# A change to a kernel

A Trainium2 kernel in Tile for eight cores. Each change is traced through the code before it is run; then its result is given, and at the end why.

## The inputs

From the reference program:

~~~python
kernel_name = 'mk_flamingo_gated_d1_seqx_r4_d9c9ec'
~~~

The reference program's inputs, by name, type and shape, before any split over the cores:

~~~text
x: bfloat16 [4, 512, 512]
ctx_1024: bfloat16 [4, 512, 256]
g_xattn: bfloat16 [1]
g_ffn: bfloat16 [1]
L0_xattn_Wq: bfloat16 [128, 256]
L0_xattn_bq: bfloat16 [128]
L0_xattn_Wk: bfloat16 [128, 256]
L0_xattn_bk: bfloat16 [128]
L0_ffn_Wr: bfloat16 [64, 512]
L0_ffn_router_bias: bfloat16 [64]
L0_ffn_affinity: bfloat16 [64, 4]
L0_ffn_te_W1: bfloat16 [256, 512]
L0_ffn_te_b1: bfloat16 [256]
L0_ffn_te_W2: bfloat16 [4, 256]
L0_ffn_te_b2: bfloat16 [4]
L0_ffn_Wg: bfloat16 [64, 512, 128]
L0_ffn_Wu: bfloat16 [64, 512, 128]
L0_ffn_Wd: bfloat16 [64, 128, 512]
L0_ffn_Sg: bfloat16 [2, 512, 512]
L0_ffn_Su: bfloat16 [2, 512, 512]
L0_ffn_Sd: bfloat16 [2, 512, 512]
~~~

## The kernel

This version passes the check below.

~~~python
import numpy as np
import concourse.bass as bass
from concourse import mybir
from concourse.libnrt import (
    PhysicalAddress,
    get_dma_mask_from_physical,
    logical_to_physical_core_id,
)
from concourse.kernels.custom_comms.operand import DstId, remote_transfer
from concourse.masks import make_identity
dt = mybir.dt
BF, FH, F32 = dt.bfloat16, dt.float16, dt.float32
ACT = mybir.ActivationFunctionType
ALU = mybir.AluOpType
AX = mybir.AxisListType
ENG = mybir.EngineType
NT = 4
P = 128
EL = 32
CAP = 24
NG = 8
GE = 4
NX = 4
XPOS = 8
LV = -(-P // CAP) - 1
EDGES = (0, 256, 384, 512)
NQ = len(EDGES) - 1
def input_shard_spec():
    b = ("core_a", "core_b")
    return {
        "x": (b, None, None),
        "ctx_1024": (b, None, None),
        "L0_ffn_Wg": ("hbm", None, None),
        "L0_ffn_Wu": ("hbm", None, None),
        "L0_ffn_Wd": ("hbm", None, None),
        "L0_ffn_Sg": ("hbm", None, None),
        "L0_ffn_Su": ("hbm", None, None),
        "L0_ffn_Sd": ("hbm", None, None),
    }
def kernel(tc, ins, outs):
    nc = tc.nc
    with (
        tc.sbuf_pool(name="keep", bufs=1) as keep,
        tc.psum_pool(name="ps", bufs=1) as ps,
        tc.manual_schedule(engines={ENG.PE, ENG.DVE, ENG.Activation}),
    ):
        body(tc, nc, ins, outs[0], keep, ps)
def body(tc, nc, ins, out, keep, ps):
    I = {k.replace("L0_xattn_", "").replace("L0_ffn_", ""): v for k, v in ins.items()}
    sync, act, pool, dve, pe = nc.sync, nc.scalar, nc.gpsimd, nc.vector, nc.tensor
    mid_cm = tc.sbuf_pool(name="mid", bufs=1)
    mid = mid_cm.__enter__()
    attn_cm = tc.sbuf_pool(name="attn", bufs=1)
    ap = attn_cm.__enter__()
    def PT(shape, dtype, tag):
        return ps.tile(shape, dtype, name=tag, tag=tag, bufs=4 if tag == "acc" else 2)
    def pbc(a, n=P):
        return a.partition_broadcast(n)
    def row(a):
        return a.rearrange("(o n) -> o n", o=1)
    idb = keep.tile([P, P], BF, name="idb")
    make_identity(nc, idb[:])
    idh = keep.tile([P, P], FH, name="idh")
    make_identity(nc, idh[:])
    ctx_sb = ap.tile([P, NT, 256], BF, name="ctx_sb")
    wq_sb = ap.tile([P, 256], BF, name="wq_sb")
    wk_sb = ap.tile([P, 256], BF, name="wk_sb")
    x_sb = ap.tile([P, NT, 512], BF, name="x_sb")
    act.dma_start(out=wq_sb[:], in_=I["Wq"][:, :])
    act.dma_start(out=wk_sb[:], in_=I["Wk"][:, :])
    for t in range(0, NT, 2):
        sync.dma_start(out=ctx_sb[:, t:t + 2], in_=I["ctx_1024"][0, t * P:t * P + 256, :].rearrange("(t p) c -> p t c", p=P))
    for t in range(0, NT, 2):
        sync.dma_start(out=x_sb[:, t:t + 2], in_=I["x"][0, t * P:t * P + 256, :].rearrange("(t p) c -> p t c", p=P))
    warm = keep.tile([P, 1], F32, name="warm")
    dve.memset(warm[:], 0.0)
    act.activation(out=warm[:], in_=warm[:], func=ACT.Exp)
    zero = ap.tile([P, 512], BF, name="zero")
    dve.memset(zero[:], 0.0)
    def keep_warm(n, tag="acc"):
        pz = PT([P, 512], F32, tag)
        for _ in range(n):
            pe.matmul(pz[:], lhsT=zero[:, :P], rhs=zero[:], start=True, stop=True)
    keep_warm(5)
    bqk = ap.tile([P, 2], BF, name="bqk")
    act.dma_start(out=bqk[:, 0:1], in_=I["bq"][:].rearrange("(p o) -> p o", o=1))
    act.dma_start(out=bqk[:, 1:2], in_=I["bk"][:].rearrange("(p o) -> p o", o=1))
    w1_sb = ap.tile([P, 2, 512], BF, name="w1_sb")
    w2_sb = ap.tile([4, 256], BF, name="w2_sb")
    b1_sb = ap.tile([1, 256], BF, name="b1_sb")
    b2_sb = ap.tile([1, 4], BF, name="b2_sb")
    g2 = keep.tile([P, 2], BF, name="g2")
    sync.dma_start(out=g2[:, 0:1], in_=pbc(I["g_xattn"][:]))
    sync.dma_start(out=g2[:, 1:2], in_=pbc(I["g_ffn"][:]))
    sync.dma_start(out=w1_sb[:], in_=I["te_W1"][:, :].rearrange("(c p) d -> p c d", p=P))
    sync.dma_start(out=w2_sb[:], in_=I["te_W2"][:, :])
    sync.dma_start(out=b1_sb[:], in_=row(I["te_b1"][:]))
    sync.dma_start(out=b2_sb[:], in_=row(I["te_b2"][:]))
    mhalf = keep.tile([P, NT], F32, name="mhalf")
    pool.memset(mhalf[:], -0.5)
    h = (pool.partition_id()) % 2
    wr_sb = ap.tile([64, 512], BF, name="wr_sb")
    rb_sb = ap.tile([P, 64], BF, name="rb_sb")
    af_sb = ap.tile([P, 64, 4], BF, name="af_sb")
    for i, off in ((0, h * 32), (1, 32 - h * 32)):
        pool.dma_start(out=wr_sb[i * 32:(i + 1) * 32, :], in_=I["Wr"][bass.ds(off, 32), :])
        pool.dma_start(out=rb_sb[:, i * 32:(i + 1) * 32], in_=pbc(I["router_bias"][bass.ds(off, 32)]))
        pool.dma_start(out=af_sb[:, i * 32:(i + 1) * 32, :], in_=pbc(I["affinity"][bass.ds(off, 32), :]))
    sg_sb = keep.tile([P, 4, 512], BF, name="sg_sb")
    su_sb = keep.tile([P, 4, 512], BF, name="su_sb")
    sd_sb = keep.tile([P, 4, 512], BF, name="sd_sb", tag="sd")
    sync.dma_start(out=sg_sb[:], in_=I["Sg"][0, :, :].rearrange("(p k) f -> p k f", k=4))
    sync.dma_start(out=su_sb[:], in_=I["Su"][0, :, :].rearrange("(p k) f -> p k f", k=4))
    wg_all = keep.tile([P, EL, 4, 128], BF, name="wg_all")
    wu_all = keep.tile([P, EL, 4, 128], BF, name="wu_all")
    wd_all = keep.tile([P, EL, 512], BF, name="wd_all")
    for g in range(NG):
        es = slice(g * GE, (g + 1) * GE)
        sync.dma_start(out=wg_all[:, es], in_=I["Wg"][es, :, :].rearrange("e (p k) f -> p e k f", k=4))
        sync.dma_start(out=wu_all[:, es], in_=I["Wu"][es, :, :].rearrange("e (p k) f -> p e k f", k=4))
        sync.dma_start(out=wd_all[:, es], in_=I["Wd"][es, :, :].rearrange("e f d -> f e d"))
        if g == 0:
            sync.dma_start(out=sd_sb[:], in_=I["Sd"][0, :, :].rearrange("(j p) d -> p j d", p=P))
    ups = keep.tile([P, P], FH, name="ups")
    pool.memset(ups[:], 1.0)
    pool.affine_select(out=ups[:], in_=ups[:], compare_op=ALU.is_gt, fill=0.0, base=0,
                       pattern=[[1, P]], channel_multiplier=-1)
    one1 = keep.tile([P, P], FH, name="one1")
    pool.memset(one1[:], 1.0)
    avg = keep.tile([P, 1], FH, name="avg")
    pool.memset(avg[:], 1.0 / 512)
    ctab = np.zeros((P, 32 + 32 + LV + NX + 40 + NX * EL), np.float32)
    ctab[:, :32] = np.where(np.arange(32) < CAP, np.arange(1, 33), -1.0)
    ctab[:, 32:64] = np.arange(32)
    ctab[:, 64:64 + LV] = CAP * np.arange(1, LV + 1)
    ctab[:, 64 + LV:64 + LV + NX] = np.arange(1, NX + 1)
    ctab[:, 64 + LV + NX:104 + LV + NX] = NX * np.arange(40)
    ctab[:, 104 + LV + NX:] = (np.arange(EL) * EL ** np.arange(NX)[:, None]).reshape(-1)
    iota_t = nc.inline_tensor(ctab)
    consts = keep.tile([P, ctab.shape[1]], F32, name="consts")
    pool.dma_start(out=consts[:], in_=iota_t[:, :])
    iota = consts[:, 0:32]
    eidx = consts[:, 32:64]
    lvls = consts[:, 64:64 + LV]
    xidx = consts[:, 64 + LV:64 + LV + NX]
    rnds = consts[:, 64 + LV + NX:104 + LV + NX]
    epack = consts[:, 104 + LV + NX:].rearrange("p (x e) -> p x e", x=NX)
    flat = keep.tile([P, NT, 512], FH, name="flat")
    flatT = keep.tile([P, 4, 512], FH, name="flatT", tag="fT")
    x1h = keep.tile([P, NT, 512], FH, name="x1h")
    tg = keep.tile([P, 2], F32, name="tg")
    wsel = keep.tile([P, NT, EL], F32, name="wsel")
    pos1 = keep.tile([P, NT, EL], F32, name="pos1")
    cumf = keep.tile([P, LV, EL], F32, name="cumf")
    rbase = keep.tile([P, 1], F32, name="rbase")
    nr_i = keep.tile([1, 1], dt.int32, name="nr_i")
    hsh = keep.tile([P, 4, 512], BF, name="hsh", tag="hsh")
    ctxT = ap.tile([P, 2, 512], BF, name="ctxT")
    wqT = ap.tile([P, 2, P], BF, name="wqT")
    wkT = ap.tile([P, 2, P], BF, name="wkT")
    qT = ap.tile([P, 512], F32, name="qT")
    kT = ap.tile([P, 512], F32, name="kT")
    bqkf = ap.tile([P, 2], F32, name="bqkf")
    pw = PT([P, 4, P], BF, "w")
    for c in range(2):
        pe.transpose(pw[:, c, :], wq_sb[:, c * P:(c + 1) * P], idb[:])
    for c in range(2):
        pe.transpose(pw[:, 2 + c, :], wk_sb[:, c * P:(c + 1) * P], idb[:])
    pcs = []
    for c in range(2):
        pc = PT([P, 4, P], BF, "gu")
        for t in range(NT):
            pe.transpose(pc[:, t, :], ctx_sb[:, t, c * P:(c + 1) * P], idb[:])
        pcs.append(pc)
    act.copy(out=wqT[:], in_=pw[:, 0:2, :])
    dve.tensor_copy(out=wkT[:], in_=pw[:, 2:4, :])
    act.copy(out=ctxT[:, 0, :], in_=pcs[0][:].rearrange("p t f -> p (t f)"))
    dve.tensor_copy(out=ctxT[:, 1, :], in_=pcs[1][:].rearrange("p t f -> p (t f)"))
    dve.tensor_copy(out=bqkf[:], in_=bqk[:])
    xln = ap.tile([P, NT, 512], FH, name="xln")
    mv = ap.tile([P, NT, 2], F32, name="mv")
    def ln1_stats(t):
        st = ap.tile([P, 6], F32, name=f"st{t}")
        dve.bn_stats(out=st[:], in_=x_sb[:, t, :])
        dve.bn_aggr(out=mv[:, t, :], in_=st[:])
    pq = PT([P, 512], F32, "w")
    pk = PT([P, 512], F32, "gu")
    for c in range(2):
        pe.matmul(pk[:], lhsT=wkT[:, c, :], rhs=ctxT[:, c, :], start=c == 0, stop=c == 1)
    for c in range(2):
        pe.matmul(pq[:], lhsT=wqT[:, c, :], rhs=ctxT[:, c, :], start=c == 0, stop=c == 1)
    ln1_stats(0)
    act.activation(out=kT[:, 256:], in_=pk[:, 256:], func=ACT.Identity, bias=bqkf[:, 1:2])
    dve.tensor_scalar(out=kT[:, :256], in0=pk[:, :256], scalar1=bqkf[:, 1:2], scalar2=None, op0=ALU.add)
    act.activation(out=qT[:, :256], in_=pq[:, :256], func=ACT.Identity, bias=bqkf[:, 0:1])
    dve.tensor_scalar(out=qT[:, 256:], in0=pq[:, 256:], scalar1=bqkf[:, 0:1], scalar2=None, op0=ALU.add)
    act.activation(out=tg[:], in_=g2[:], func=ACT.Tanh)
    en = []
    for m in range(NT):
        p_ = PT([P, 512], F32, "acc")
        pe.matmul(p_[:], lhsT=qT[:, m * P:(m + 1) * P], rhs=kT[:], start=True, stop=True)
        en.append(p_)
    rs1_ = ap.tile([P, NT], F32, name="rs1_")
    ve1 = ap.tile([P, NT], F32, name="ve1")
    def ln1_rstd(a, b):
        pool.tensor_scalar(out=ve1[:, a:b], in0=mv[:, a:b, 1], scalar1=1e-5, scalar2=None, op0=ALU.add)
        pool.tensor_tensor(out=rs1_[:, a:b], in0=ve1[:, a:b], in1=mhalf[:, a:b], op=ALU.pow)
    def ln1_apply(t):
        dve.tensor_scalar(out=xln[:, t, :], in0=x_sb[:, t, :], scalar1=mv[:, t, 0:1], scalar2=rs1_[:, t:t + 1],
                          op0=ALU.subtract, op1=ALU.mult)
    attT = ap.tile([P, 4, 512], FH, name="attT")
    xlnT = ap.tile([P, 4, 512], FH, name="xlnT")
    nm = ap.tile([P, NT], F32, name="nm")
    zs = ap.tile([P, NT], F32, name="zs")
    rz = ap.tile([P, NT], F32, name="rz")
    prs, p16s = [], []
    def soft_max(m):
        dve.tensor_reduce(out=nm[:, m:m + 1], in_=en[m][:], axis=AX.X, op=ALU.max, negate=True)
        pr = ap.tile([P, 512], F32, name="pr", tag="pr", bufs=2)
        act.activation(out=pr[:], in_=en[m][:], func=ACT.Exp, bias=nm[:, m:m + 1], accum_out=zs[:, m:m + 1])
        prs.append(pr)
    def soft_scale(m):
        dve.reciprocal(out=rz[:, m:m + 1], in_=zs[:, m:m + 1])
        p16 = ap.tile([P, 512], FH, name="p16", tag="p16", bufs=2)
        dve.tensor_scalar(out=p16[:], in0=prs[m][:], scalar1=rz[:, m:m + 1], scalar2=None, op0=ALU.mult)
        px = PT([P, 4, P], FH, "w")
        for n in range(4):
            pe.transpose(px[:, n, :], p16[:, n * P:(n + 1) * P], idh[:])
        (act.copy if m != 2 else dve.tensor_copy)(out=attT[:, :, m * P:(m + 1) * P], in_=px[:])
    wrT = ap.tile([P, 4, 64], BF, name="wrT")
    w2T = ap.tile([P, 2, 4], BF, name="w2T")
    w1T = ap.tile([P, 4, 2, P], BF, name="w1T")
    def tr_w1(c):
        pw = PT([P, 4, P], BF, "gu")
        for k in range(4):
            pe.transpose(pw[:, k, :], w1_sb[:, c, k::4], idb[:])
        return lambda: act.copy(out=w1T[:, :, c, :], in_=pw[:])
    def tr_wr():
        pw = PT([P, 4, 64], BF, "gu")
        for k in range(4):
            pe.transpose(pw[:, k, :], wr_sb[:, k::4], idb[:64, :64])
        act.copy(out=wrT[:], in_=pw[:])
        pw = PT([P, 2, 4], BF, "gu")
        for c in range(2):
            pe.transpose(pw[:, c, :], w2_sb[:, c * P:(c + 1) * P], idb[:4, :4])
        act.copy(out=w2T[:], in_=pw[:])
    def xln_tr(k, eng):
        px = PT([P, 4, P], FH, "gu")
        for t in range(NT):
            pe.transpose(px[:, t, :], xln[:, t, k * P:(k + 1) * P], idh[:])
        eng(out=xlnT[:, k, :], in_=px[:].rearrange("p t f -> p (t f)"))
    ev0 = tr_w1(0)
    ev1 = tr_w1(1)
    ln1_stats(1)
    ln1_rstd(0, 2)
    soft_max(0)
    soft_max(1)
    ev0()
    ln1_stats(2)
    soft_scale(0)
    soft_max(2)
    ev1()
    ln1_stats(3)
    ln1_rstd(2, 4)
    soft_scale(1)
    soft_max(3)
    ln1_apply(0)
    ln1_apply(1)
    soft_scale(2)
    ln1_apply(2)
    ln1_apply(3)
    soft_scale(3)
    xln_tr(0, dve.tensor_copy)
    xln_tr(1, act.copy)
    xln_tr(2, dve.tensor_copy)
    xln_tr(3, act.copy)
    tr_wr()
    xm = [PT([P, 512], F32, "acc") for _ in range(NT)]
    for t in range(NT):
        for n in range(4):
            pe.matmul(xm[t][:, :256], lhsT=xlnT[:, n, t * P:(t + 1) * P], rhs=attT[:, n, :256], start=n == 0, stop=n == 3)
    act.activation(out=warm[:], in_=warm[:], func=ACT.Gelu)
    x1 = ap.tile([P, NT, 512], F32, name="x1")
    sx = ap.tile([P, NT, 4], F32, name="sx")
    pmean = PT([P, 4], F32, "gu")
    for t in range(NT):
        for n in range(4):
            pe.matmul(xm[t][:, 256:], lhsT=xlnT[:, n, t * P:(t + 1) * P], rhs=attT[:, n, 256:], start=n == 0, stop=n == 3)
    def x1_sum(t):
        pm = xm[t]
        dve.scalar_tensor_tensor(out=x1[:, t, :], in0=pm[:], scalar=tg[:, 0:1], in1=x_sb[:, t, :],
                                 op0=ALU.mult, op1=ALU.add, accum_out=sx[:, t, 0:1])
        dve.tensor_scalar(out=sx[:, t, 1:2], in0=sx[:, t, 0:1], scalar1=-1.0 / 512, scalar2=None, op0=ALU.mult)
        sq = ap.tile([P, 512], F32, name="sq", tag="sq", bufs=1)
        act.activation(out=sq[:], in_=x1[:, t, :], func=ACT.Square, bias=sx[:, t, 1:2], accum_out=sx[:, t, 2:3])
        pool.tensor_scalar(out=sx[:, t, 2:3], in0=sx[:, t, 2:3], scalar1=1.0 / 512, scalar2=1e-5, op0=ALU.mult, op1=ALU.add)
        pool.tensor_tensor(out=sx[:, t, 3:4], in0=sx[:, t, 2:3], in1=mhalf[:, 0:1], op=ALU.pow)
    def x1_norm(t):
        dve.tensor_scalar(out=flat[:, t, :], in0=x1[:, t, :], scalar1=sx[:, t, 1:2], scalar2=sx[:, t, 3:4],
                          op0=ALU.add, op1=ALU.mult)
        for k in range(4):
            pe.matmul(pmean[:, k:k + 1], lhsT=flat[:, t, k::4], rhs=avg[:], start=t == 0 and k == 0,
                      stop=t == NT - 1 and k == 3, skip_group_check=True)
        px = PT([P, 4, P], FH, "w")
        for k in range(4):
            pe.transpose(px[:, k, :], flat[:, t, k::4], idh[:])
        return px
    def x1_tr(t, px):
        (act.copy if t < 3 else dve.tensor_copy)(out=flatT[:, :, t * P:(t + 1) * P], in_=px[:])
    dve.memset(pmean[:], 0.0)
    keep_warm(6, "gu")
    x1_sum(0)
    x1_sum(1)
    x1_sum(2)
    px0 = x1_norm(0)
    x1_sum(3)
    x1_tr(0, px0)
    px1 = x1_norm(1)
    x1_tr(1, px1)
    px2 = x1_norm(2)
    x1_tr(2, px2)
    px3 = x1_norm(3)
    meanT = ap.tile([P, 4], FH, name="meanT")
    dve.tensor_copy(out=meanT[:], in_=pmean[:])
    ph1 = PT([P, 2], F32, "gu")
    for c in range(2):
        for k in range(4):
            pe.matmul(ph1[:, c:c + 1], lhsT=w1T[:, k, c, :], rhs=meanT[:, k:k + 1], start=k == 0, stop=False)
        pe.matmul(ph1[:, c:c + 1], lhsT=b1_sb[0:1, c * P:(c + 1) * P], rhs=one1[0:1, 0:1], start=False, stop=True)
    h1 = ap.tile([P, 2], FH, name="h1")
    act.activation(out=h1[:], in_=ph1[:], func=ACT.Gelu)
    x1_tr(3, px3)
    afh = ap.tile([P, 64, 4], F32, name="afh")
    pool.tensor_scalar(out=afh[:], in0=af_sb[:], scalar1=0.5, scalar2=None, op0=ALU.mult)
    plg = PT([P, NT, 64], F32, "acc")
    for t in range(NT):
        for k in range(4):
            pe.matmul(plg[:, t, :], lhsT=flatT[:, k, t * P:(t + 1) * P], rhs=wrT[:, k, :], start=k == 0, stop=k == 3)
    ptl = PT([P, 4], F32, "gu")
    for c in range(2):
        pe.matmul(ptl[:], lhsT=h1[:, c:c + 1].to_broadcast([P, P]), rhs=w2T[:, c, :], start=c == 0, stop=False)
    pe.matmul(ptl[:], lhsT=one1[0:1, :], rhs=b2_sb[0:1, :], start=False, stop=True)
    sh_ps = {}
    def shared_mm(j, which, tag):
        w_ = (sg_sb, su_sb)[which]
        p_ = PT([P, 512], F32, tag)
        for k in range(4):
            pe.matmul(p_[:], lhsT=w_[:, k, j * P:(j + 1) * P], rhs=flatT[:, k, :], start=k == 0, stop=k == 3)
        sh_ps[j, which] = p_
    def shared_act(j):
        sl = mid.tile([P, 512], F32, name="sls", tag="sls", bufs=1)
        act.activation(out=sl[:], in_=sh_ps[j, 0][:], func=ACT.Silu)
        dve.scalar_tensor_tensor(out=hsh[:, j, :], in0=sl[:], scalar=tg[:, 1:2], in1=sh_ps[j, 1][:],
                                 op0=ALU.mult, op1=ALU.mult)
    shared_mm(0, 0, "acc")
    shared_mm(0, 1, "acc")
    tnm = ap.tile([P, 1], F32, name="tnm")
    dve.tensor_reduce(out=tnm[:], in_=ptl[:], axis=AX.X, op=ALU.max, negate=True)
    te = ap.tile([P, 4], F32, name="te")
    tz = ap.tile([P, 1], F32, name="tz")
    act.activation(out=te[:], in_=ptl[:], func=ACT.Exp, bias=tnm[:], accum_out=tz[:])
    for t in range(NT):
        act.mul(out=x1h[:, t, :], in_=x1[:, t, :], mul=0.5)
    rbf = mid.tile([P, 64], F32, name="rbf")
    pool.tensor_copy(out=rbf[:], in_=rb_sb[:])
    dom = mid.tile([P, 64], F32, name="dom")
    domt = mid.tile([P, 64, 4], F32, name="domt")
    dve.tensor_tensor(out=domt[:], in0=afh[:], in1=te[:].unsqueeze(1).broadcast_to([P, 64, 4]), op=ALU.mult)
    trz = mid.tile([P, 1], F32, name="trz")
    dve.reciprocal(out=trz[:], in_=tz[:])
    dve.tensor_reduce(out=dom[:], in_=domt[:], axis=AX.X, op=ALU.add)
    domb = ap.tile([P, 64], F32, name="domb")
    dve.scalar_tensor_tensor(out=domb[:], in0=dom[:], scalar=trz[:], in1=rb_sb[:], op0=ALU.mult, op1=ALU.add)
    se = mid.tile([P, NT, 64], F32, name="se")
    dve.tensor_tensor(out=se[:], in0=plg[:], in1=domb[:].unsqueeze(1).broadcast_to([P, NT, 64]), op=ALU.add)
    lg = mid.tile([P, NT, 64], F32, name="lg")
    pool.tensor_tensor(out=lg[:], in0=se[:], in1=rbf[:].unsqueeze(1).broadcast_to([P, NT, 64]), op=ALU.subtract)
    t8 = mid.tile([P, NT, 8], F32, name="t8")
    for t in range(NT):
        dve.max(out=t8[:, t, :], in_=se[:, t, :])
    mloc = mid.tile([P, NT, EL], FH, name="mloc")
    dve.tensor_tensor(out=mloc[:], in0=se[:, :, :EL], in1=t8[:, :, 3:4].broadcast_to([P, NT, EL]), op=ALU.is_ge)
    ppos = PT([P, NT, EL], F32, "gu")
    pe.matmul(ppos[:], lhsT=ups[:], rhs=mloc[:], start=True, stop=True)
    lmx = mid.tile([P, NT], F32, name="lmx")
    dve.tensor_reduce(out=lmx[:], in_=lg[:], axis=AX.X, op=ALU.max, negate=True)
    mk = mid.tile([P, NT, 64], FH, name="mk")
    dve.tensor_tensor(out=mk[:], in0=se[:], in1=t8[:, :, 3:4].broadcast_to([P, NT, 64]), op=ALU.is_ge)
    dve.scalar_tensor_tensor(out=pos1[:], in0=ppos[:], scalar=1.0, in1=mloc[:], op0=ALU.add, op1=ALU.mult)
    def make_sel(pos, eng):
        s = keep.tile([P, GE, NT, 32], FH, name="sel", tag="sel", bufs=3)
        eng.tensor_tensor(
            out=s[:],
            in0=pos.rearrange("p t e -> p e t").unsqueeze(3).broadcast_to([P, GE, NT, 32]),
            in1=iota.unsqueeze(1).unsqueeze(1).broadcast_to([P, GE, NT, 32]),
            op=ALU.is_equal)
        return s
    sel0 = make_sel(pos1[:, :, 0:GE], dve)
    pcnt = PT([P, NT, EL], F32, "gu")
    pe.matmul(pcnt[:], lhsT=one1[:], rhs=mloc[:], start=True, stop=True)
    shared_mm(1, 0, "acc")
    ee = mid.tile([P, NT, 64], F32, name="ee")
    s2 = mid.tile([P, NT], F32, name="s2")
    em = mid.tile([P, NT, 64], F32, name="em")
    s1 = mid.tile([P, NT], F32, name="s1")
    rs1 = mid.tile([P, NT], F32, name="rs1")
    ce = mid.tile([P, EL], F32, name="ce")
    def w_logits():
        for t in range(NT):
            act.activation(out=ee[:, t, :], in_=lg[:, t, :], func=ACT.Exp, bias=lmx[:, t:t + 1],
                           accum_out=s2[:, t:t + 1])
        pool.tensor_tensor(out=em[:], in0=ee[:], in1=mk[:], op=ALU.mult)
    def w_weights():
        dve.tensor_reduce(out=s1[:], in_=em[:], axis=AX.X, op=ALU.add)
        dve.scalar_tensor_tensor(out=s1[:], in0=s2[:], scalar=1e-8, in1=s1[:], op0=ALU.mult, op1=ALU.add)
        dve.reciprocal(out=rs1[:], in_=s1[:])
        dve.tensor_scalar(out=rs1[:], in0=rs1[:], scalar1=tg[:, 1:2], scalar2=None, op0=ALU.mult)
        pool.tensor_tensor(out=wsel[:], in0=em[:, :, :EL], in1=rs1[:].unsqueeze(2).broadcast_to([P, NT, EL]), op=ALU.mult)
    def x_count():
        dve.tensor_reduce(out=ce[:], in_=pcnt[:].rearrange("p t e -> p e t"), axis=AX.X, op=ALU.max)
    def x_list():
        fl = mid.tile([P, LV, EL], F32, name="fl")
        dve.tensor_tensor(out=fl[:], in0=ce[:].unsqueeze(1).broadcast_to([P, LV, EL]),
                          in1=lvls.unsqueeze(2).broadcast_to([P, LV, EL]), op=ALU.is_gt)
        cu = mid.tile([P, LV, EL], F32, name="cu")
        f2 = fl[:].rearrange("p j e -> p (j e)")
        dve.tensor_tensor_scan(out=cu[:].rearrange("p j e -> p (j e)"), data0=f2, data1=f2, initial=0.0,
                               op0=ALU.add, op1=ALU.max)
        pool.tensor_tensor(out=cumf[:], in0=cu[:], in1=fl[:], op=ALU.mult)
        nrf = mid.tile([P, 40], F32, name="nrf")
        dve.tensor_scalar(out=nrf[:], in0=rnds, scalar1=cu[:, LV - 1, EL - 1:EL], scalar2=None, op0=ALU.is_lt)
        nrs = mid.tile([1, 1], F32, name="nrs")
        dve.tensor_reduce(out=nrs[:], in_=nrf[0:1, :], axis=AX.X, op=ALU.add)
        dve.tensor_copy(out=nr_i[:], in_=nrs[:])
        pool.memset(rbase[:], 0.0)
    attn_cm.__exit__(None, None, None)
    with tc.sbuf_pool(name="moe", bufs=1) as mp:
        rx = [mp.tile([P, 7, NT, EDGES[q + 1] - EDGES[q]], BF, name=f"rx{q}") for q in range(NQ)]
        packs = {}
        def packed(kind, n):
            shape, dtype = ([GE, NT, 32], BF) if kind == "hb" else ([GE, P], FH)
            if n == "f" or n >= 6:
                if kind not in packs:
                    tag = "hsh" if kind == "hb" else "sd"
                    packs[kind] = keep.tile([P, 4] + shape, dtype, name=f"{kind}p", tag=tag)
                    if kind == "hb":
                        pool.memset(packs[kind][:, :, :, :, CAP:], 0.0)
                return packs[kind][:, 3 if n == 'f' else n - 6]
            t_ = (mid if n < 2 else mp).tile([P] + shape, dtype, name=f"{kind}{n}")
            if kind == "hb":
                pool.memset(t_[:, :, :, CAP:], 0.0)
            return t_[:]
        def shared_down(t):
            pe.matmul(acc[t][:], lhsT=idh[:], rhs=x1h[:, t, :], start=True, stop=False, skip_group_check=True)
            for j in range(4):
                pe.matmul(acc[t][:], lhsT=hsh[:, j, t * P:(t + 1) * P], rhs=sd_sb[:, j, :],
                          start=False, stop=False, skip_group_check=True)
        class Group:
            def __init__(self, n, pos, wts, weights, sel=None, eng=None):
                self.hb = packed("hb", n)
                self.ST = packed("ST", n)
                self.weights = weights
                self.wts = wts
                self.sel = sel if sel is not None else make_sel(pos, eng or dve)
                self.XT = mid.tile([P, 4, GE, NT, CAP], FH, name="XT", tag="XT", bufs=2)
            def gather(self, k):
                px = PT([P, GE, NT, CAP], F32, "w")
                for t in range(NT):
                    pe.matmul(px[:, :, t, :], lhsT=flat[:, t, k::4], rhs=self.sel[:, :, t, :CAP],
                              start=True, stop=True)
                (dve.tensor_copy if k > 1 else act.copy)(
                    out=self.XT[:, k].rearrange("p e t s -> p (e t s)"), in_=px[:].rearrange("p e t s -> p (e t s)"))
            def gu_start(self):
                self.pgu = [PT([P, GE, NT * CAP], F32, "gu") for _ in range(2)]
            def gu_mm(self, q, e):
                w_ = self.weights(e)[q]
                for k in range(4):
                    pe.matmul(self.pgu[q][:, e], lhsT=w_[:, k, :],
                              rhs=self.XT[:, k, e].rearrange("p t s -> p (t s)"), start=k == 0, stop=k == 3)
            def gu_silu(self):
                self.sl = mid.tile([P, GE, NT * CAP], F32, name="sl", tag="sl", bufs=1)
                act.activation(out=self.sl[:], in_=self.pgu[0][:], func=ACT.Silu)
            def gu_mul(self):
                dve.tensor_tensor(out=self.hb[:, :, :, :CAP],
                                  in0=self.sl[:].rearrange("p e (t s) -> p e t s", t=NT),
                                  in1=self.pgu[1][:].rearrange("p e (t s) -> p e t s", t=NT), op=ALU.mult)
            def y_start(self, lo, hi):
                self.lo, self.hi, self.w = lo, hi, hi - lo
                self.Y = mp.tile([P, GE, self.w], BF, name="Y", tag="Y", bufs=6)
            def y(self, e0, tag="w", eng=0):
                n = 512 // self.w
                py = PT([P, n, self.w], F32, tag)
                for i in range(n):
                    pe.matmul(py[:, i], lhsT=self.hb[:, e0 + i].rearrange("p t s -> p (t s)"),
                              rhs=self.weights(e0 + i)[2][:, self.lo:self.hi], start=True, stop=True)
                (act.copy if eng else dve.tensor_copy)(out=self.Y[:, e0:e0 + n, :], in_=py[:])
            def make_selw(self):
                self.selw = mid.tile([P, GE, NT, 32], FH, name="selw", tag="selw", bufs=2)
                self.selw_inst = pool.tensor_tensor(
                    out=self.selw[:], in0=self.sel[:],
                    in1=self.wts.rearrange("p t e -> p e t").unsqueeze(3).broadcast_to([P, GE, NT, 32]),
                    op=ALU.mult)
            def st(self):
                pst = PT([P, GE, P], FH, "w")
                for e in range(GE):
                    pe.transpose(pst[:, e, :], self.selw[:, e].rearrange("p t s -> p (t s)"), idh[:])
                act.copy(out=self.ST, in_=pst[:])
            def combine(self, lo, hi, last=False):
                for e in range(GE):
                    for t in range(NT):
                        r = slice(t * 32, t * 32 + 32)
                        pe.matmul(acc[t][:, lo:hi], lhsT=self.ST[r, e, :], rhs=self.Y[r, e, lo - self.lo:hi - self.lo],
                                  start=False, stop=last and e == GE - 1,
                                  tile_position=(t * 32, 0), skip_group_check=True)
        def base_group(g, sel=None, eng=None):
            es = slice(g * GE, g * GE + GE)
            return Group(g, pos1[:, :, es], wsel[:, :, es],
                         lambda e: (wg_all[:, g * GE + e], wu_all[:, g * GE + e], wd_all[:, g * GE + e, :]), sel, eng)
        def extra_list():
            cr = mp.tile([P, LV, EL], F32, name="cr")
            pool.tensor_scalar(out=cr[:], in0=cumf[:], scalar1=rbase[:], scalar2=None, op0=ALU.subtract)
            oh = mp.tile([P, NX, LV, EL], FH, name="oh")
            dve.tensor_tensor(out=oh[:], in0=cr[:].unsqueeze(1).broadcast_to([P, NX, LV, EL]),
                              in1=xidx.unsqueeze(2).unsqueeze(3).broadcast_to([P, NX, LV, EL]), op=ALU.is_equal)
            ohe = mp.tile([P, NX, EL], F32, name="ohe")
            dve.tensor_reduce(out=ohe[:], in_=oh[:].rearrange("p x j e -> p x e j"), axis=AX.X, op=ALU.add)
            pool.tensor_tensor(out=oh[:], in0=oh[:],
                               in1=lvls.unsqueeze(1).unsqueeze(3).broadcast_to([P, NX, LV, EL]), op=ALU.mult)
            bx = mp.tile([P, NX], F32, name="bx")
            tmp = mp.tile([P, NX, EL], F32, name="tmpe")
            pool.tensor_tensor(out=tmp[:], in0=ohe[:], in1=epack, op=ALU.mult)
            big = mp.tile([P, NT, NX, EL], FH, name="big")
            bigw = mp.tile([P, NT, NX, EL], FH, name="bigw")
            for t in range(NT):
                pool.tensor_tensor(out=big[:, t], in0=ohe[:], in1=pos1[:, t].unsqueeze(1).broadcast_to([P, NX, EL]), op=ALU.mult)
                pool.tensor_tensor(out=bigw[:, t], in0=ohe[:], in1=wsel[:, t].unsqueeze(1).broadcast_to([P, NX, EL]), op=ALU.mult)
            pool.tensor_scalar(out=rbase[:], in0=rbase[:], scalar1=float(NX), scalar2=None, op0=ALU.add)
            return oh, bx, tmp, big, bigw
        def extra_weights(lst, at):
            oh, bx, tmp, big, bigw = lst
            ex = mp.tile([1, 1], dt.int32, name="ex")
            exf = mp.tile([1, 1], F32, name="exf")
            dve.tensor_reduce(out=exf[:], in_=tmp[0:1].rearrange("p x e -> p (x e)"), axis=AX.X, op=ALU.add)
            dve.tensor_copy(out=ex[:], in_=exf[:])
            ids = nc.values_load(ex[0:1, 0:1], engines=[ENG.SP], min_val=0, max_val=EL ** NX - 1)
            xg, xu, xd = [(wg_all, wu_all)[w_][:, j * GE:(j + 1) * GE] for w_, j in ((0, at), (1, at), (0, at + 2))]
            xd = xd.rearrange("p e k f -> p e (k f)")
            for i in range(NX):
                d = bass.ds((ids // EL ** i) % EL, 1)
                sync.dma_start(out=xg[:, i:i + 1], in_=I["Wg"][d, :, :].rearrange("e (p k) f -> p e k f", k=4))
                sync.dma_start(out=xu[:, i:i + 1], in_=I["Wu"][d, :, :].rearrange("e (p k) f -> p e k f", k=4))
                sync.dma_start(out=xd[:, i:i + 1], in_=I["Wd"][d, :, :].rearrange("e f d -> f e d"))
            return lambda e: (xg[:, e], xu[:, e], xd[:, e])
        def extra_slots(lst):
            oh, bx, tmp, big, bigw = lst
            dve.tensor_reduce(out=bx[:], in_=oh[:].rearrange("p x j e -> p x (j e)"), axis=AX.X, op=ALU.add)
            px_ = mp.tile([P, NT, NX], F32, name="posx")
            wx_ = mp.tile([P, NT, NX], F32, name="wx")
            dve.tensor_reduce(out=px_[:], in_=big[:], axis=AX.X, op=ALU.add)
            dve.tensor_reduce(out=wx_[:], in_=bigw[:], axis=AX.X, op=ALU.add)
            dve.tensor_tensor(out=px_[:], in0=px_[:], in1=bx[:].unsqueeze(1).broadcast_to([P, NT, NX]), op=ALU.subtract)
            return px_[:], wx_[:]
        def extra_group(n, slots, weights):
            return Group(n, *slots, weights)
        def steps(g, nxt, prv, ahead=None, st=None):
            if prv is not None:
                prv.y_start(0, EDGES[1])
            def nxt_gather(k):
                if nxt is not None:
                    nxt.gather(k)
            g.gu_start()
            g.gu_mm(0, 0)
            nxt_gather(0)
            g.gu_mm(0, 1)
            nxt_gather(1)
            g.gu_mm(0, 2)
            if prv is not None:
                prv.y(0, eng=0)
            g.gu_mm(0, 3)
            g.gu_silu()
            nxt_gather(2)
            if ahead is not None:
                ahead()
            g.gu_mm(1, 0)
            if prv is not None:
                prv.y(2, eng=1)
            g.gu_mm(1, 1)
            nxt_gather(3)
            g.gu_mm(1, 2)
            if st is not None:
                st.st()
            g.gu_mm(1, 3)
            g.gu_mul()
        order = list(range(XPOS)) + ["x"] + list(range(XPOS, NG))
        groups = [base_group(0, sel0)]
        w_logits()
        groups[0].gather(0)
        groups[0].gather(1)
        x_count()
        groups[0].gather(2)
        groups[0].gather(3)
        act.activation(out=warm[:], in_=warm[:], func=ACT.Silu)
        shared_mm(1, 1, "acc")
        done = []
        clear = [(q, r) for q in range(NQ) for r in range(7)]
        groups.append(base_group(1))
        def make_next(n):
            def make():
                if n + 2 <= NG:
                    o = order[n + 2]
                    groups.append(extra_group(NG, slots, xw) if o == "x" else base_group(o))
            return make
        for n in range(NG + 1):
            nxt = groups[n + 1] if n + 1 <= NG else None
            prv = groups[n - 1] if n else None
            late = groups[n] if n > 5 else prv
            if n:
                late.make_selw()
            if n == 5:
                groups[5].make_selw()
            steps(groups[n], nxt, prv, make_next(n), st=late)
            if n == 0:
                w_weights()
            if n == 5:
                groups[5].st()
            if 1 <= n <= 4:
                shared_act(n - 1)
            if n in (2, 3):
                for which in range(2):
                    shared_mm(n, which, "acc")
            if n == 1:
                x_list()
            if n == 2:
                lst = extra_list()
            if n == 4:
                xw = extra_weights(lst, 0)
            if n == 5:
                slots = extra_slots(lst)
                acc = [PT([P, 512], F32, "acc") for _ in range(NT)]
                for t in range(NT):
                    shared_down(t)
                nr = nc.values_load(nr_i[0:1, 0:1], min_val=0, max_val=40)
            if n == NG - 1:
                tc.mark_branch_hint_location("more", hint="LikelyTaken")
            if n > 3:
                with tc.issue_after(late.selw_inst.ins):
                    for q, r in clear[:6]:
                        pool.memset(rx[q][:, r], 0.0)
                clear = clear[6:]
            if n:
                done.append(prv)
            if n > 4:
                for d in done[:2]:
                    d.combine(0, EDGES[1])
                done = done[2:]
        assert not clear
        last = groups[-1]
        last.y_start(0, EDGES[1])
        last.y(0, "w", 0)
        last.y(2, "w", 1)
        with tc.If(nr > 1, preferred_fallthrough_block=True, label="more"):
            with tc.For_i(1, nr):
                fallback(extra_list, extra_weights, extra_slots, extra_group, steps)
        pball = keep.tile([P, NT * 512], BF, name="pball", tag="fT")
        pb = [pball[:, NT * EDGES[q]:NT * EDGES[q + 1]].rearrange("p (t d) -> p t d", t=NT) for q in range(NQ)]
        def evac_piece(q, both=True):
            lo, hi = EDGES[q], EDGES[q + 1]
            for t in range(NT):
                (act.copy if t % 2 or not both else dve.tensor_copy)(out=pb[q][:, t, :], in_=acc[t][:, lo:hi])
        def send_piece(cc, q):
            for arm in tc.SwitchCoreId([ENG.Pool], n=256):
                rank = arm.logical % 8
                first = arm.logical - rank
                def phys(lg_):
                    return logical_to_physical_core_id(lg_ % 128, arm.node_id_4, trn_type="TRN2")
                root = phys(first)
                pa = PhysicalAddress.from_phys(root)
                if rank:
                    cc.remote_dma_fused([remote_transfer(
                        dst_ids=[DstId(rid=pa.rid, pnc=pa.pnc)],
                        dma_engine_mask=get_dma_mask_from_physical(arm.pa.phys, root),
                        remote_sem=cc.sems[q].sem,
                        src=pb[q].rearrange("p t d -> p (t d)"),
                        dst=rx[q][:, rank - 1].rearrange("p t d -> p (t d)"))])
                else:
                    n = sum(bin(get_dma_mask_from_physical(phys(first + r), root)).count("1") for r in range(1, 8))
                    cc.wait_entry_barrier(synchronizes=[rx[q][:]])
                    cc.wait_inc(cc.sems[q], n, acquire=[rx[q][:]])
                    if q == 0:
                        for b in (2, 3):
                            sum_first(pool, b)
        def sum_first(eng, b):
            a0 = pb[0] if b == 0 else rx[0][:, 2 * b - 1]
            eng.tensor_tensor(out=rx[0][:, 2 * b], in0=a0, in1=rx[0][:, 2 * b], op=ALU.add)
        def finish_first():
            for b in range(4):
                if b < 2:
                    sum_first(dve, b)
                dst = rx[0][:, 2 * b]
                sync.dma_start(out=out[b, :, :EDGES[1]].rearrange("(t p) d -> p t d", p=P), in_=dst)
        def finish_rest():
            dsts = [pb[0]] + [rx[0][:, 2 * b - 1] for b in range(1, 4)]
            for q in range(1, NQ):
                lo, hi = EDGES[q] - EDGES[1], EDGES[q + 1] - EDGES[1]
                for b in range(4):
                    a0 = pb[q] if b == 0 else rx[q][:, 2 * b - 1]
                    dve.tensor_tensor(out=dsts[b][:, :, lo:hi], in0=a0, in1=rx[q][:, 2 * b], op=ALU.add)
                    if q == NQ - 1:
                        (sync, act)[b % 2].dma_start(out=out[b, :, EDGES[1]:].rearrange("(t p) d -> p t d", p=P), in_=dsts[b])
        def y_rest(gs):
            for i, g in enumerate(gs):
                g.y_start(EDGES[1], 512)
                for j in range(2):
                    g.y(2 * j, ("w", "gu")[i % 2], j)
        done.append(last)
        with tc.collective(replica_groups=[list(range(8))], shared_outs=[r[:] for r in rx], sems=NQ) as cc:
            y_rest(groups[:2])
            for d in done:
                d.combine(0, EDGES[1], last=d is last)
            evac_piece(0)
            send_piece(cc, 0)
            y_rest(groups[2:5])
            for g in groups[:5]:
                g.combine(EDGES[1], 512)
            y_rest(groups[5:7])
            y_rest(groups[7:])
            finish_first()
            for q in range(1, NQ):
                for g in groups[5:]:
                    g.combine(EDGES[q], EDGES[q + 1], last=g is last)
                evac_piece(q)
                send_piece(cc, q)
            finish_rest()
    mid_cm.__exit__(None, None, None)
def fallback(extra_list, extra_weights, extra_slots, extra_group, steps):
    lst = extra_list()
    xw = extra_weights(lst, 1)
    xg = extra_group("f", extra_slots(lst), xw)
    for k in range(4):
        xg.gather(k)
    steps(xg, None, None)
    xg.make_selw()
    xg.st()
    for lo, hi in ((0, 256), (256, 512)):
        xg.y_start(lo, hi)
        for e0 in (0, 2):
            xg.y(e0)
        xg.combine(lo, hi)
~~~

## The check

Each version is built for the chip and then run in the instruction-level simulator with its race detector on. The run must end, and the outputs must be finite and agree with the reference within bounds. A version can fail by a data race, a semaphore race, a deadlock, NaN or inf, wrong values, a read of memory that it has not written, or a refusal by the build. The simulator fills memory that was never written with NaN and refuses most reads of bytes that still belong to an earlier tile. Tile gives a tile its slot at its first write; tiles of one tag take their slots in the order in which the code first writes them, while other ready work may be reordered; a deadlock over slots is found when the kernel is built.

## Change 1, to the kernel above

~~~diff
--- before.py
+++ after.py
@@ -676,12 +676,16 @@
                 root = phys(first)
                 pa = PhysicalAddress.from_phys(root)
                 if rank:
+                    mask = get_dma_mask_from_physical(arm.pa.phys, root)
                     cc.remote_dma_fused([remote_transfer(
                         dst_ids=[DstId(rid=pa.rid, pnc=pa.pnc)],
-                        dma_engine_mask=get_dma_mask_from_physical(arm.pa.phys, root),
+                        dma_engine_mask=mask,
                         remote_sem=cc.sems[q].sem,
                         src=pb[q].rearrange("p t d -> p (t d)"),
-                        dst=rx[q][:, rank - 1].rearrange("p t d -> p (t d)"))])
+                        dst=rx[q][:, rank - 1].rearrange("p t d -> p (t d)"))], local_sem=cc.sems[NQ + q])
+                    for j in range(NQ if q == NQ - 1 else 0):
+                        cc.wait_inc(cc.sems[NQ + j], bin(mask).count("1"), acquire_for_writing=[pb[j]],
+                                    block_collective=True)
                 else:
                     n = sum(bin(get_dma_mask_from_physical(phys(first + r), root)).count("1") for r in range(1, 8))
                     cc.wait_entry_barrier(synchronizes=[rx[q][:]])
@@ -693,11 +697,11 @@
             a0 = pb[0] if b == 0 else rx[0][:, 2 * b - 1]
             eng.tensor_tensor(out=rx[0][:, 2 * b], in0=a0, in1=rx[0][:, 2 * b], op=ALU.add)
         def finish_first():
-            for b in range(4):
-                if b < 2:
-                    sum_first(dve, b)
-                dst = rx[0][:, 2 * b]
-                sync.dma_start(out=out[b, :, :EDGES[1]].rearrange("(t p) d -> p t d", p=P), in_=dst)
+            for b in range(2):
+                sum_first(dve, b)
+            for arm in tc.SwitchCoreId([ENG.SP], n=256):
+                for b in range(4 if arm.logical % 8 == 0 else 0):
+                    sync.dma_start(out=out[b, :, :EDGES[1]].rearrange("(t p) d -> p t d", p=P), in_=rx[0][:, 2 * b])
         def finish_rest():
             dsts = [pb[0]] + [rx[0][:, 2 * b - 1] for b in range(1, 4)]
             for q in range(1, NQ):
@@ -713,7 +717,7 @@
                 for j in range(2):
                     g.y(2 * j, ("w", "gu")[i % 2], j)
         done.append(last)
-        with tc.collective(replica_groups=[list(range(8))], shared_outs=[r[:] for r in rx], sems=NQ) as cc:
+        with tc.collective(replica_groups=[list(range(8))], shared_outs=[r[:] for r in rx], sems=2 * NQ) as cc:
             y_rest(groups[:2])
             for d in done:
                 d.combine(0, EDGES[1], last=d is last)
~~~

### Trace

1. Hunks in order.
   - Hunk 1 (`send_piece`): names `mask`, adds `local_sem=cc.sems[NQ + q]` to the send, and on ranks 1 to 7 at q = 2 adds three waits on `cc.sems[NQ + j]` with `acquire_for_writing=[pb[j]]` and `block_collective=True`. It touches `pb[0..2]` and semaphore indices 3, 4, 5, on Pool.
   - Hunk 2 (`finish_first`): the two DVE sums stay; the four stores of columns 0 to 255 move into a `SwitchCoreId([ENG.SP], n=256)` that issues them only where `arm.logical % 8 == 0`. It touches `rx[0][:, 0]`, `[:, 2]`, `[:, 4]`, `[:, 6]` and `out`.
   - Hunk 3: `sems=NQ` becomes `sems=2 * NQ`, 3 to 6.
   No tile, tag, shape or PSUM bank changes.

2. Semaphore indices. `EDGES = (0, 256, 384, 512)` gives NQ = 3. Sends use remote semaphores 0, 1, 2 and local semaphores 3, 4, 5. The highest index is 5 and six are requested, so indexing closes. Each local semaphore has one send per core as its source: `send_piece(cc, 0)`, then 1, then 2. The danger given by the Trainium skill's DMA page, two in-flight transfers filling one count, needs a shared semaphore; here each of the three sends has its own. The local and remote sets do not overlap, so arrivals from a peer cannot satisfy a local wait.

3. Counts. Root waits for `sum(bin(get_dma_mask_from_physical(phys(first + r), root)).count("1") for r in range(1, 8))`, which is one increment per engine of each sender's mask. The new wait uses `bin(mask).count("1")`, with `mask = get_dma_mask_from_physical(arm.pa.phys, root)`.
   Question: does the local side count in the same unit, or in 16 as an ordinary DMA does? The printed remote count shows that this primitive increments once per engine in the mask. The Trainium skill's reason for 16 is that each participating engine posts a +1, so with a fused send on the masked engines the same unit for the sender is the consistent reading. The internals of `remote_dma_fused` are not printed; nothing printed contradicts the count.

4. Loop of waits. `range(NQ if q == NQ - 1 else 0)`: q = 0 gives no trip, q = 1 none, q = 2 gives j = 0, 1, 2. At that point all three sends have been issued by the same Pool stream: q = 0 before `y_rest(groups[2:5])`, q = 1 and q = 2 in the last loop. Every wait has an earlier producer. The waits stand after the q = 2 send in the arm, so that send is not held behind a wait on itself.

5. Can the waits form a cycle across cores? A sender's Pool waits for its own sends. Root's Pool runs `cc.wait_entry_barrier` and `cc.wait_inc(cc.sems[q], n, ...)`, and its counts come from those sends. Root receives at q = 0, 1, 2 in the same order as the senders issue, and no sender waits on anything that root produces after its wait for q = 2. Sends 0 and 1 do not depend on the waits, which come later. The effect of `block_collective=True` inside the builder is not printed; its name ties the wait to the end of the collective, and no Pool work follows `send_piece(cc, 2)` within the collective. No cycle appears.

6. Overwrite of the send buffer. `finish_rest` has `dsts = [pb[0]] + ...`; at q = 1 DVE writes `pb[0][:, :, 0:128]`, and at q = 2 `pb[0][:, :, 128:256]`. On ranks 1 to 7, `pb[0]` is the source of send 0.
   Question: with an explicit local semaphore, does DVE still wait until the DMA has read it? The wait for j = 0 acquires `pb[0]` for writing, and the code writes it before `finish_rest()`. The first DVE write of `pb[0]` in `finish_rest` comes after that acquire in program order, so Tile has an edge from the Pool wait to it. Send 0's source is protected until the full mask count has arrived. `pb[1]` and `pb[2]` are only read by `finish_rest` (`a0 = pb[q]`), and reading beside a DMA read is harmless.

7. Does `sum_first(dve, 0)` on a sender disturb a send in flight? It writes `rx[0][:, 0]`, reads `pb[0]` and `rx[0][:, 0]`, and no send reads rx. On a sender, rx is local memory holding the zeros from `pool.memset(rx[q][:, r], 0.0)`: 21 entries consumed 6 per trip for n = 4 to 7, then `assert not clear`. Nothing unwritten is read.

8. Root's stores. On root, `rx[0][:, 4]` and `[:, 6]` are summed by Pool in the q = 0 arm after the acquire of `rx[0][:]`; `[:, 0]` and `[:, 2]` by DVE in `finish_first`, first `pb[0] + rx[0][:, 0]`, then `rx[0][:, 1] + rx[0][:, 2]`. The switch follows both in the code, and Tile orders the stores by their reads. Previously sum and store alternated; now both sums precede all stores. For b = 0..3 the sources are indices 0, 2, 4, 6, as before. `finish_rest` overwrites `rx[0][:, 1]`, `[:, 3]`, `[:, 5]`: odd indices, which no store in flight reads. Values on root agree with the version before.

9. The switch on SP. A plain HWDGE copy issued by SP with 128 partitions of SBUF is legal by the Trainium skill's DMA page. Arms of ranks 1 to 7 have an empty body, since `range(0)` issues nothing.
   Question: can a DMA completion missing in one arm hang a later instruction? Tile owns these semaphores, and the kernel already puts SP DMAs inside control flow that may not run: `fallback` under `tc.If(nr > 1)` issues `sync.dma_start` of Wg, Wu and Wd. Later SP stores in `finish_rest` read odd rx slots and `pb[0]`, and write columns 256 to 511, disjoint from the stores in the arm. How an empty arm lowers is not printed; the code gives no mechanism for a failure.

10. Outputs of ranks 1 to 7. Columns 0 to 255 of `out` are now never stored there.
    Question: are those outputs judged? Before the change such a core stored `pb[0] + 0` in `out[0]` and zeros in `out[1]` to `out[3]`, since its rx holds only zeros. No rank from 1 to 7 held the reference output, yet that version passes, so comparison with the reference must take only root's output. The residual risk is a finiteness test on every core's buffer; the printed lines do not decide that. No kernel instruction reads `out`, so there is no unwritten read within the kernel.

11. Weighing. The riskiest new access is DVE's write of `pb[0]` in `finish_rest` while send 0 may still read it; `cc.wait_inc(cc.sems[NQ + j], bin(mask).count("1"), acquire_for_writing=[pb[j]], ...)` at j = 0 closes it. Remaining doubts, in order: unwritten columns on ranks that do not hold the result (NaN), the local increment unit (hang), and the empty SP arms (build). None is shown by the printed lines. The forecast is a pass.

Verdict before the run: it passes the check (chance of passing: 69 in 100).

### Result

The version passed the check.

## Why change 1 passed

A near version failed with a semaphore race:

~~~text
concourse.bass_interp.WorkerRaceCondition: Worker process crashed during simulation: 3 (exit code 1)
Worker 3 raised bass_rust.SemaphoreRace: DVE (I-12649) waits for semaphore $104 collective_3_88 >= 16, which can be met by Pool (I-1906) (incremented it to 16) and also by Pool (I-2823) (incremented it to 32): on hardware the wait may pass after either.
~~~

From that version to this one:

~~~diff
--- before.py
+++ after.py
@@ -683,7 +683,8 @@
                         remote_sem=cc.sems[q].sem,
                         src=pb[q].rearrange("p t d -> p (t d)"),
-                        dst=rx[q][:, rank - 1].rearrange("p t d -> p (t d)"))], local_sem=cc.sems[NQ])
-                    cc.wait_inc(cc.sems[NQ], bin(mask).count("1"), acquire_for_writing=[pb[q]],
-                                block_collective=q == NQ - 1)
+                        dst=rx[q][:, rank - 1].rearrange("p t d -> p (t d)"))], local_sem=cc.sems[NQ + q])
+                    for j in range(NQ if q == NQ - 1 else 0):
+                        cc.wait_inc(cc.sems[NQ + j], bin(mask).count("1"), acquire_for_writing=[pb[j]],
+                                    block_collective=True)
                 else:
                     n = sum(bin(get_dma_mask_from_physical(phys(first + r), root)).count("1") for r in range(1, 8))
@@ -717,5 +718,5 @@
                     g.y(2 * j, ("w", "gu")[i % 2], j)
         done.append(last)
-        with tc.collective(replica_groups=[list(range(8))], shared_outs=[r[:] for r in rx], sems=NQ + 1) as cc:
+        with tc.collective(replica_groups=[list(range(8))], shared_outs=[r[:] for r in rx], sems=2 * NQ) as cc:
             y_rest(groups[:2])
             for d in done:
~~~

The easiest place to break is the reuse of `pb[0]`. On ranks 1 to 7 it is the source of the q = 0 send, and `finish_rest` has DVE write sums into it through `dsts = [pb[0]] + ...`. The write is safe only if a count proves that this very send is done.

`local_sem=cc.sems[NQ + q]` gives each of the three sends its own semaphore (indices 3, 4, 5; `sems=2 * NQ` supplies six). The j = 0 wait, with `acquire_for_writing=[pb[j]]`, ties that write to `cc.sems[3]`. A wait in an arm still binds work after the join, where a dependent waits for the largest count that any arm declares, and the three blocking waits follow the last send, so none holds back a send.

The near version put all three sends on `cc.sems[NQ]`, with only the q = 2 wait blocking. A non-blocking `wait_inc` merely declares the count, so Pool could issue the q = 1 send meanwhile. The message shows the result: DVE waits for 16, and one Pool instruction brings the semaphore to 16, another to 32. Likely these are the q = 0 and q = 1 sends and DVE's write of `pb[0]`; the message names only ids.

The deciding rule is the one that step 2 cites: one semaphore per transfer in flight, unless the wait takes the total of all their increments, or the later transfer's increments are ordered after the wait or after the increments that it counts. The message reports the ambiguity that breaking it leaves.

The trace in hindsight. The forecast was right. Step 6 decided it, with step 2's separate semaphores. Step 9 has a slip: "Later SP stores in `finish_rest` read odd rx slots and `pb[0]`". By `(sync, act)[b % 2]` SP takes b = 0 and 2, so it reads `pb[0]` and `rx[0][:, 3]`; slots 1 and 5 go through Activation. The conclusion is unaffected. Step 5 is wrong that root's Pool runs `cc.wait_inc(cc.sems[q], n, ...)`: without `block_collective` it executes nothing, and root's later uses of `rx[q]` wait for the count, Pool's two sums at q = 0 among them. Its guess about `block_collective=True` is also off: the wait runs on Pool and holds the later sends, signals and waits of this collective. The absence of a cycle still holds. Step 11 calls DVE's write of `pb[0]` a new access, but `finish_rest` made that write before the change; only its guard is new.

Step 3's local count, step 5's `block_collective` and step 9's empty arm rested on unprinted builder behaviour. The pass settles for the simulator that the count can be reached, that nothing hangs, that empty SP arms build, and that columns 0 to 255 unstored on ranks 1 to 7 do not fail the check. None of this was run on a chip.

To carry over. When sends that may be in flight together get local completion semaphores, check that each has its own, or that the wait takes the total of all their increments, or that a later send's increments are ordered after the wait or after the increments that it counts, and that the first write to its source buffer is tied to that semaphore's count; a non-blocking `wait_inc` does not by itself separate the sends.
